# Expert-slot tail: write-back of unused slots from a filler source, output-buffer waits, and relocated token buffers at the start of the last pass

A Trainium2 kernel in raw Bass for eight cores, reviewed for correctness before it was run.

## The reference

~~~python
import numpy as np
import jax
import jax.numpy as jnp
def _softmax(x, axis=-1):
    return jax.nn.softmax(x, axis=axis)
def _gelu(x):
    return jax.nn.gelu(x, approximate=True)
def _silu(x):
    return jax.nn.silu(x)
def _sigmoid(x):
    return jax.nn.sigmoid(x)
def _layernorm(x, axis=-1, eps=1e-5):
    m = jnp.mean(x, axis=axis, keepdims=True)
    v = jnp.var(x, axis=axis, keepdims=True)
    return (x - m) / jnp.sqrt(v + eps)
def _scatter_add(tgt, idx, src, axis=0):
    return tgt.at[idx].add(src)
def _segment_sum(src, seg, n):
    return jax.ops.segment_sum(src, seg, n)
kernel_name = 'mk_sandwich_d1_jaxref_1024_4cd6b0'
def setup_inputs(seed: int = 0):
    np.random.seed(seed)
    _w = jnp.asarray
    def _L0_attn_setup():
        import jax, jax.numpy as jnp
        import numpy as np
        B, N, QD = (4, 4096, 1024)
        HEADS, DIM_HEAD = (8, 64)
        HID = HEADS * DIM_HEAD
        SCALE = DIM_HEAD ** (-0.5)
        key = jax.random.key(seed)
        ks = jax.random.split(key, 6)
        s_in = 1.0 / np.sqrt(QD)
        s_h = 1.0 / np.sqrt(HID)
        return {'x': jax.random.normal(ks[0], (B, N, QD), dtype=jnp.float32), 'Wq': jax.random.uniform(ks[1], (QD, HID), jnp.float32, -s_in, s_in), 'Wk': jax.random.uniform(ks[2], (QD, HID), jnp.float32, -s_in, s_in), 'Wv': jax.random.uniform(ks[3], (QD, HID), jnp.float32, -s_in, s_in), 'Wo': jax.random.uniform(ks[4], (HID, QD), jnp.float32, -s_h, s_h), 'bo': jax.random.uniform(ks[5], (QD,), jnp.float32, -s_h, s_h)}
    _L0_attn_in = _L0_attn_setup()
    def _L0_ffn_setup():
        import jax, jax.numpy as jnp
        import numpy as np
        TOP_K = 2
        key = jax.random.key(seed)
        ks = jax.random.split(key, 8)
        B, S, D = (2, 2048, 1024)
        N_r, N_s = (16, 2)
        u = jax.random.normal(ks[0], (B, S, D), dtype=jnp.float32)
        centroids = jax.random.normal(ks[1], (N_r, D), dtype=jnp.float32)
        expert_biases = jnp.zeros((N_r,), dtype=jnp.float32)
        Wr = jax.random.normal(ks[2], (N_r, D, D), dtype=jnp.float32) * (1.0 / np.sqrt(D))
        br = jax.random.normal(ks[3], (N_r, D), dtype=jnp.float32) * 0.01
        Ws = jax.random.normal(ks[4], (N_s, D, D), dtype=jnp.float32) * (1.0 / np.sqrt(D))
        bs = jax.random.normal(ks[5], (N_s, D), dtype=jnp.float32) * 0.01
        return {'u': u, 'centroids': centroids, 'expert_biases': expert_biases, 'Wr': Wr, 'br': br, 'Ws': Ws, 'bs': bs}
    _L0_ffn_in = _L0_ffn_setup()
    _d = {
        "L0_attn_x": _L0_attn_in["x"],
        "L0_attn_Wq": _L0_attn_in["Wq"],
        "L0_attn_Wk": _L0_attn_in["Wk"],
        "L0_attn_Wv": _L0_attn_in["Wv"],
        "L0_attn_Wo": _L0_attn_in["Wo"],
        "L0_attn_bo": _L0_attn_in["bo"],
        "L0_ffn_centroids": _L0_ffn_in["centroids"],
        "L0_ffn_expert_biases": _L0_ffn_in["expert_biases"],
        "L0_ffn_Wr": _L0_ffn_in["Wr"],
        "L0_ffn_br": _L0_ffn_in["br"],
        "L0_ffn_Ws": _L0_ffn_in["Ws"],
        "L0_ffn_bs": _L0_ffn_in["bs"],
    }
    _x0 = _d["L0_attn_x"]
    _d["L0_attn_x"] = jax.random.normal(jax.random.fold_in(jax.random.key(seed), 1), (8, 4096, 1024), dtype=_x0.dtype)
    del _x0
    return _d
def reference(L0_attn_x, L0_attn_Wq, L0_attn_Wk, L0_attn_Wv, L0_attn_Wo, L0_attn_bo, L0_ffn_centroids, L0_ffn_expert_biases, L0_ffn_Wr, L0_ffn_br, L0_ffn_Ws, L0_ffn_bs):
    def _L0_attn_ref(x, Wq, Wk, Wv, Wo, bo):
        import jax, jax.numpy as jnp
        import numpy as np
        B, N, QD = (4, 4096, 1024)
        HEADS, DIM_HEAD = (8, 64)
        HID = HEADS * DIM_HEAD
        SCALE = DIM_HEAD ** (-0.5)
        b, n, _ = x.shape
        q = x @ Wq
        k = x @ Wk
        v = x @ Wv
        def split_heads(t):
            return t.reshape(b, n, HEADS, DIM_HEAD).transpose(0, 2, 3, 1)
        q = split_heads(q)
        k = split_heads(k)
        v = split_heads(v)
        q = jax.nn.softmax(q, axis=-2) * SCALE
        k = jax.nn.softmax(k, axis=-1)
        context = jnp.einsum('bhdn,bhen->bhde', k, v)
        out = jnp.einsum('bhde,bhdn->bhen', context, q)
        out = out.transpose(0, 3, 1, 2).reshape(b, n, HID)
        return out @ Wo + bo
    def _L0_ffn_ref(u, centroids, expert_biases, Wr, br, Ws, bs):
        import jax, jax.numpy as jnp
        import numpy as np
        TOP_K = 2
        N_r = centroids.shape[0]
        N_s = Ws.shape[0]
        raw_scores = jnp.einsum('bsd,ed->bse', u, centroids)
        s = jax.nn.softmax(raw_scores + expert_biases, axis=-1)
        topk_vals, topk_idx = jax.lax.top_k(s, TOP_K)
        g_topk = jnp.sum(jax.nn.one_hot(topk_idx, N_r, dtype=s.dtype) * topk_vals[..., None], axis=-2)
        xe = jnp.einsum('bsd,eod->bseo', u, Wr) + br
        routed = jnp.einsum('bse,bseo->bso', g_topk, xe)
        shared = (jnp.einsum('bsd,eod->bso', u, Ws) + jnp.sum(bs, axis=0)) / N_s
        return u + routed + shared
    x = L0_attn_x
    x = x + _layernorm(_L0_attn_ref(_layernorm(x, axis=-1), L0_attn_Wq, L0_attn_Wk, L0_attn_Wv, L0_attn_Wo, L0_attn_bo), axis=-1)
    x = x + _layernorm(_L0_ffn_ref(_layernorm(x, axis=-1), L0_ffn_centroids, L0_ffn_expert_biases, L0_ffn_Wr, L0_ffn_br, L0_ffn_Ws, L0_ffn_bs), axis=-1)
    return x
~~~

## The kernel before

This version passed the check below.

Parts that the change does not touch are left out, as marked.

~~~python
from contextlib import contextmanager
import numpy as np
import ml_dtypes
import concourse.bass as bass
import concourse.mybir as mybir
from concourse.bass_utils import run_bass_kernel_spmd
F32 = mybir.dt.float32
BF16 = mybir.dt.bfloat16
U32 = mybir.dt.uint32
I32 = mybir.dt.int32
AF = mybir.ActivationFunctionType
ALU = mybir.AluOpType
AX = mybir.AxisListType
N_CORES = 8
NTOK = 4096
D = 1024
P = 128
NT = NTOK // P
NG = NT // 4
HEADS = 8
DH = 64
HID = 512
SCALE = DH ** -0.5
NE = 16
NSH = 2
EPS = 1e-5
CAP = NTOK // P
SURE = 2 * NTOK // P
NSLOT = 2 * NTOK // P + NE - 1
NU = 13
RES = 13
PRE = (1, 2, 4, 6, 8, 10, 12, 14)
BATCHES = [(4 * b, 4) for b in range(7)] + [(28, 2), (30, 2)]
NB = len(BATCHES)
QTR = 2 * D
WSZ = 8 * D
HALF = WSZ // 2
class Queues:
    def __init__(self):
        self.lists = {k: [] for k in "PVAGS"}
        self.count = {}
        self.token = {}
        self.sem = {}
        self.seen = {}
        self.now = None
    def own(self, eng, fn):
# ... lines 47 to 53 left out
    def wait(self, e, *key):
        chan, value = self.token[key]
        mark = (self.now, chan)
        if self.seen.get(mark, 0) < value:
            self.seen[mark] = value
            e.wait_ge(self.sem[chan], value)
    def emit(self, eng, e):
        self.now = eng
        for fn, chan, step in self.lists[eng]:
# ... lines 63 to 65 left out
            if chan != eng:
                for one in done:
                    one.then_inc(self.sem[chan], 16)
            else:
                if done is not None:
                    done.then_inc(self.sem[chan], 1)
@contextmanager
def from_table(nc, e, prefix, tab, row, cols):
    first = nc.next_id()
    regs = [e.alloc_register(f"row{row}_{c}_{first}") for c, _ in cols]
# ... lines 76 to 86 left out
def build_nc():
    nc = bass.Bass("TRN2", target_bir_lowering=False)
    def ext(name, shape, dt=F32):
        return nc.dram_tensor(name, shape, dt, kind="ExternalInput").ap()
# ... lines 91 to 96 left out
    cen = ext("cen", [P, 8 * NE])
    ebi = ext("ebi", [P, NE])
    wr = ext("wr", [NE, P, WSZ])
    ws = ext("ws", [NSH, P, WSZ])
    brr = ext("brr", [NE, D])
    bss = ext("bss", [NSH, D])
    sq_in = ext("sq_in", [P, 4 * P], BF16)
    cst_in = ext("cst_in", [P, 80])
    out = nc.dram_tensor("out", [NTOK, D], F32, kind="ExternalOutput").ap()
    def internal(name, shape, dt):
        return nc.dram_tensor(name, shape, dt, kind="Internal").ap()
    wbf = internal("wbf", [NE + 1, P, WSZ], BF16)
    xd = internal("xd", [NE * NTOK, D], BF16)
    yr = internal("yr", [NSLOT * P, D], F32)
    gtd = internal("gtd", [NE + NSH, NTOK], BF16)
    size = 212736
    base, _ = nc.bump_sbuf(size, "left", align_bytes=128)
    AT = nc.alloc_sbuf_tensor_at
    def at(name, shape, dt, off):
        return AT(name, shape, dt, offset=base + off)
    XH = 0
    WB = 131072
    V8 = WB + 3 * 16384
    CN = V8 + 8192
    xh = [at(f"xh{t}", [P, D], F32, XH + t * 4096) for t in range(NT)]
    cur = [CN]
    def const(name, shape, dt):
        n = int(np.prod(shape[1:])) * (2 if dt == BF16 else 4)
        t = at(name, shape, dt, cur[0])
        cur[0] += (n + 31) // 32 * 32
        return t
    sq = const("sq", [P, 4 * P], BF16)
    eye = sq[:, 0:P]
    upper = sq[:, P:2 * P]
    ones = sq[:, 2 * P:3 * P]
    rows3 = sq[:, 3 * P:4 * P]
    ct = const("ct", [P, 8 * NE], BF16)
    ebr = const("ebr", [P, NE], F32)
    cst = const("cst", [P, 80], F32)
    iota16 = cst[:, 0:16]
    ebase = cst[:, 16:32]
    thr32 = cst[:, 32:64]
    thr5 = cst[:, 64:69]
    pcol = cst[:, 69:70]
    prep = cst[:, 71:80]
    ones16 = const("ones16", [P, 16], F32)
    epsc = const("epsc", [P, 1], F32)
    pos = const("pos", [P, 2 * NT], U32)
    gate = const("gate", [P, 2 * NT], F32)
    cA = const("cA", [P, NT], F32)
    nm2 = const("nm2", [P, NT], F32)
    rs2 = const("rs2", [P, NT], F32)
    nr2 = const("nr2", [P, NT], F32)
    eall = const("eall", [P, 2 * NT], F32)
    zidx = const("zidx", [P, NE], U32)
    tabi = const("tabi", [P, 6], I32)
    bn = [const(f"bn{i}", [P, 12], F32) for i in range(2)]
    ag = [const(f"ag{i}", [P, 8], F32) for i in range(2)]
    lv = [const(f"lv{i}", [P, 4], F32) for i in range(2)]
    rs = [const(f"rs{i}", [P, 4], F32) for i in range(2)]
    nmk = [const(f"nmk{i}", [P, 4], F32) for i in range(2)]
    gmk = const("gmk", [P, 4], F32)
    dmk = const("dmk", [P, 4], F32)
    alk = const("alk", [P, 4], F32)
    sgk = [const(f"sgk{i}", [P, 4], F32) for i in range(2)]
    ssb = const("ssb", [P, 4], F32)
    nqm = [const(f"nqm{i}", [P, 8], F32) for i in range(2)]
    qsm = [const(f"qsm{i}", [P, 8], F32) for i in range(2)]
    rq = [const(f"rq{i}", [P, 8], F32) for i in range(2)]
    fb = [const(f"fb{i}", [P, 4], F32) for i in range(2)]
    sml = [const(f"sml{i}", [P, 16], F32) for i in range(2)]
    RO = cur[0]
    s4 = const("s4", [P, 64], F32)
    mx = const("mx", [P, 32], F32)
    mi = const("mi", [P, 32], U32)
    d4 = const("d4", [P, 68], F32)
    e4 = const("e4", [P, 68], F32)
    mf = const("mf", [P, 8], F32)
    oh = [const(f"oh{i}", [P, 64], F32) for i in range(2)]
    Mc = const("Mc", [P, 80], BF16)
    M4 = const("M4", [P, 64], BF16)
    rt1 = const("rt1", [P, 64], F32)
    rt2 = const("rt2", [P, 64], F32)
    Gb = const("Gb", [P, 64], BF16)
    assert cur[0] - RO >= 2 * D
    sm4 = const("sm4", [P, 4], F32)
    posf = const("posf", [P, 8], F32)
    TM = (cur[0] + 127) // 128 * 128
    assert TM + 17408 <= size, TM
    OV = RES * 4096
    xr = [at(f"xr{i}", [P, D], F32, OV + i * 4096) for i in range(4)]
    hT = [at(f"hT{i}", [P, 8 * 512], BF16, OV + 16384 + i * 8192) for i in range(2)]
    hb = [at(f"hb{i}", [P, D], BF16, OV + 32768 + i * 2048) for i in range(2)]
    ekT = [at(f"ekT{c}", [P, 512], BF16, OV + 36864 + c * 1024) for c in range(4)]
    ek = [at(f"ek{i}", [P, 1024], BF16, OV + 40960 + i * 2048) for i in range(2)]
    vb = [at(f"vb{i}", [P, 512], BF16, OV + 45056 + i * 1024) for i in range(4)]
    wqb = at("wqb", [P, 8 * HID], BF16, WB + 16384)
    wkb = at("wkb", [P, 8 * HID], BF16, WB + 24576)
    wob = at("wob", [P, 4 * D], BF16, WB + 24576)
    wvb = at("wvb", [P, 8 * HID], BF16, V8)
    Mb = at("Mb", [P, 4 * D], BF16, V8)
    qs = [at(f"qs{i}", [P, HID], F32, TM + i * 2048) for i in range(2)]
    qe = [at(f"qe{i}", [P, HID], F32, TM + 4096 + i * 2048) for i in range(2)]
    qn = [at(f"qn{i}", [P, HID], BF16, TM + 8192 + i * 1024) for i in range(2)]
    Esb = at("Esb", [P, 512], F32, TM + 10240)
    ctx = at("ctx", [P, 512], BF16, TM + 12288)
    ctxT = at("ctxT", [P, 512], BF16, TM + 13312)
    bo3 = at("bo3", [P, D], BF16, TM + 14336)
    bof = at("bof", [P, D], F32, WB + 32768)
    wsa = at("wsa", [P, D], F32, OV + 49152)
    wsb = at("wsb", [P, D], F32, OV + 53248)
    wsc = at("wsc", [P, D], BF16, OV + 57344)
    stg = [at(f"stg{i}", [P, QTR], BF16, OV + 59392 + i * 4096) for i in range(4)]
    qT = [at(f"qT{t}", [P, HID], BF16, WB + (t * 1024 if t < 16 else 32768 + (t - 16) * 1024))
          for t in range(NT)]
    ub = [at(f"ub{i}", [P, D], BF16, (WB + 16384 if i < 8 else TM + 4096 - 16384) + i * 2048) for i in range(NU)]
    uT = [at(f"uT{i}", [P, D], BF16, TM + i * 2048) for i in range(2)]
    gts = at("gts", [NE, 512], BF16, TM + 16384)
    ypos = at("ypos", [P, 2 * NT], U32, TM + 16384)
    yf = at("yf", [P, 2 * NT], F32, TM + 16640)
    zero = at("zero", [P, D], BF16, WB + 32768)
    wfull = at("wfull", [P, 3 * WSZ], BF16, WB)
    xs = [at(f"xs{i}", [P, D], BF16, V8 + i * 2048) for i in range(4)]
    xsT = [at(f"xsT{i}", [P, D], BF16, TM + i * 2048) for i in range(2)]
    ro = [at(f"ro{i}", [P, D], F32, TM + 4096 + i * 4096) for i in range(3)]
    rr = [at(f"rr{i}", [P, D], F32, WB + (i * 4096 if i < 4 else 32768)) for i in range(5)]
    zo = [at(f"zo{i}", [P, D], F32, WB + 36864 + i * 4096) for i in range(2)]
    uT2 = [at(f"uT2_{i}", [P, D], BF16, WB + 45056 + i * 2048) for i in range(2)]
    gtx = [at(f"gtx{i}", [NE + NSH, NTOK // 4], BF16, V8 + i * 2048) for i in range(2)]
    acc = [at(f"acc{i}", [P, D], F32, TM + i * 4096) for i in range(3)]
    ub2 = [at(f"ub2_{i}", [P, D], BF16, (TM + 12288 if i < 2 else V8) + i * 2048) for i in range(4)]
    brx = at("brx", [NE + NSH, D], BF16, RO)
    assert TM + 17408 <= size, (TM, size)
    PA = nc.alloc_psum_tensor
    pa = [PA(f"pa{i}", [P, 1024], F32) for i in range(2)]
    pm = [pa[0][:, 0:512], pa[0][:, 512:1024], pa[1][:, 0:512], pa[1][:, 512:1024]]
    pT = [PA(f"pT{i}", [P, 1024], BF16) for i in range(2)]
    pkf = PA("pkf", [P, 1024], F32)
    pK = [pkf[:, i * 512:(i + 1) * 512].bitcast(BF16) for i in range(2)]
    n16p = pkf[:, NB % 2 * 512 + 128:NB % 2 * 512 + 144]
    last_row = []
    Q = Queues()
    put, wait = Q.put, Q.wait
    class Ring:
        def __init__(self, n):
            self.n, self.users, self.rel = n, {}, []
        def take(self, key, release):
            k = len(self.rel)
            prev = self.rel[k - self.n] if k >= self.n else None
            self.rel.append(release)
            self.users[key] = (k % self.n, prev)
        def bank(self, key):
            return self.users[key][0]
        def free(self, e, key):
            prev = self.users[key][1]
            if prev is not None:
                wait(e, *prev)
    rT = Ring(2)
    rM = Ring(4)
    def setup():
        put("S", ("sq",), lambda e: [e.dma_start(out=sq[:], in_=sq_in[:])], "d_sq")
        for t in range(8):
            X(t)
        def v0(e):
            e.memset(epsc[:], EPS)
            e.memset(ones16[:], 1.0)
            e.memset(Mc[:], 0.0)
            return e.memset(ctx[:], 0.0)
        put("V", ("set",), v0)
        put("G", ("wk",), lambda e: (wait(e, "X", 0), [e.dma_start(out=wkb[:], in_=wk[:])])[-1], "d_wk")
        put("G", ("wv",), lambda e: (wait(e, "X", 3), [e.dma_start(out=wvb[:], in_=wv[:])])[-1], "d_wv")
        put("G", ("wq",), lambda e: (wait(e, "wk"), [e.dma_start(out=wqb[:], in_=wq[:])])[-1], "d_wq")
    def tables_in(g):
        if g == 1:
            put("S", ("bof",), lambda e: [e.dma_start(out=bof[:], in_=bo[:])], "d_bof")
            put("S", ("cst",), lambda e: [e.dma_start(out=cst[:], in_=cst_in[:])], "d_cst")
            put("S", ("ebr",), lambda e: [e.dma_start(out=ebr[:], in_=ebi[:])], "d_ebr")
            put("G", ("ct",), lambda e: [e.dma_start(out=ct[:], in_=cen[:])], "d_ct")
        if g == 2:
            B3()
            half_rows()
    def xt(t):
        return xh[t] if t < RES else xr[t % 4]
    def X(t):
        def f(e):
            if t >= RES + 4:
                wait(e, "H", t - 4)
            if t >= 8:
                wait(e, "X", t - 8)
            if t == 4:
                wait(e, "wk")
            return [e.dma_start(out=xt(t)[:], in_=xin[t * P:(t + 1) * P, :])]
        put("S", ("X", t), f, f"d_x{t % 8}")
    def ST(t):
        g, i = divmod(t, 4)
        def f(e):
            wait(e, "X", t)
            if g >= 2:
                wait(e, "RS", g - 2)
            b = bn[t % 2]
            e.bn_stats(b[:, 0:6], xt(t)[:, 0:512])
            e.bn_stats(b[:, 6:12], xt(t)[:, 512:1024])
            e.drain()
            return e.bn_aggr(ag[g % 2][:, 2 * i:2 * i + 2], b[:, 0:12])
        put("V", ("ST", t), f)
    def RS(g):
        def f(e):
            wait(e, "ST", 4 * g + 3)
            if g >= 2:
                wait(e, "H", 4 * g - 5)
            if g == 0:
                wait(e, "set")
            a = ag[g % 2][:].rearrange("p (i c) -> p i c", c=2)
            e.activation(lv[g % 2][:].rearrange("p (i c) -> p i c", c=1), a[:, :, 1:2], AF.Ln, bias=epsc[:])
            e.drain()
            return e.activation(rs[g % 2][:], lv[g % 2][:], AF.Exp, scale=-0.5)
        put("A", ("RS", g), f)
    def H(t):
        g, i = divmod(t, 4)
        def f(e):
            wait(e, "RS", g)
            if t >= 2:
                wait(e, "TH", t - 2)
            return e.tensor_scalar(hb[t % 2][:], xt(t)[:], ag[g % 2][:, 2 * i:2 * i + 1],
                                   rs[g % 2][:, i:i + 1], ALU.subtract, ALU.mult)
        put("V", ("H", t), f)
    def TH(t):
        key = ("TH", t)
        rT.take(key, ("EH", t))
        def f(e):
            wait(e, "H", t)
            if t == 0:
                wait(e, "sq")
            rT.free(e, key)
            b = pT[rT.bank(key)]
            for k in range(8):
                m = e.transpose(b[:, k * P:(k + 1) * P], hb[t % 2][:, k * P:(k + 1) * P], eye)
            return m
        put("P", key, f)
    def EH(t):
        g, i = divmod(t, 4)
        def f(e):
            wait(e, "TH", t)
            if g >= 2:
                wait(e, "Q", 4 * (g - 2) + 3)
            o = hT[g % 2][:].rearrange("p (k n) -> p k n", k=8)[:, :, i * P:(i + 1) * P]
            return e.copy(o, pT[rT.bank(("TH", t))][:].rearrange("p (k n) -> p k n", k=8))
        put("A", ("EH", t), f)
    def K(g, c):
        key = ("K", g, c)
        rM.take(key, ("KE", g, c))
        def f(e):
            wait(e, "EH", 4 * g + 3)
            if g == 0:
                wait(e, "wk")
            rM.free(e, key)
            for k in range(8):
                m = e.matmul(pm[rM.bank(key)], wkb[:, k * HID + c * P:k * HID + (c + 1) * P],
                             hT[g % 2][:, k * 512:(k + 1) * 512], start=(k == 0), stop=(k == 7))
            return m
        put("P", key, f)
# ... lines 358 to 767 left out
    def X2(t):
        def f(e):
# ... lines 770 to 772 left out
            if t >= RES + 14:
                for q in range(4 * len(PRE) - 4, 4 * len(PRE)):
                    wait(e, "PS", q)
            return [e.dma_start(out=xh[t][:], in_=xin[t * P:(t + 1) * P, :])]
        put("S", ("X2", t), f, f"d_xx{t}")
    def W(t):
# ... lines 779 to 814 left out
    def Y(t):
        def f(e):
# ... lines 817 to 819 left out
            e.tensor_tensor(cA[:, t:t + 1], ag[t % 2][:, 0:1], rs[t % 2][:, 0:1], ALU.mult)
            e.scalar_tensor_tensor(xh[t][:], pa[t % 2][:], rs[t % 2][:, 0:1], xh[t][:], ALU.mult, ALU.add,
                                   accum_out=sml[t % 2][:, 0:1])
            e.drain()
# ... lines 824 to 827 left out
    def SQ(t):
        def f(e):
            wait(e, "Y", t)
            if t >= NU:
                wait(e, "SCAT", batch_of[t - NU])
                wait(e, "TU", t - NU)
            e.activation(un(t)[:], xh[t][:], AF.Square, bias=nm2[:, t:t + 1], accum_out=sml[t % 2][:, 1:2])
            e.drain()
            e.activation(sml[t % 2][:, 2:3], sml[t % 2][:, 1:2], AF.Ln, bias=epsc[:], scale=1.0 / D)
# ... lines 837 to 843 left out
    def U(t):
        def f(e):
            wait(e, "SQ", t)
            if t % 2:
                return e.tensor_scalar(un(t)[:], xh[t][:], nm2[:, t:t + 1], rs2[:, t:t + 1], ALU.add, ALU.mult)
            e.drain()
            return e.activation(un(t)[:], xh[t][:], AF.Identity, bias=nr2[:, t:t + 1], scale=rs2[:, t:t + 1])
        put("V" if t % 2 else "A", ("U", t), f)
    def TU(t):
# ... lines 853 to 1103 left out
    def tables():
# ... lines 1105 to 1111 left out
        T = s4[:, 16:32]
        S = s4[:, 32:48]
        A = s4[:, 48:64]
        B = d4[:, 0:16]
# ... lines 1116 to 1118 left out
        big = xsT[0][:].bitcast(F32)
        tf = at("tf", [P, 8], F32, TM + 15488)
        def zx(e):
            wait(e, "CN")
# ... lines 1123 to 1141 left out
        def tb(e):
# ... lines 1143 to 1192 left out
            dr()
            return e.tensor_copy(tabi[:], tf[:, 0:6])
        put("V", ("TB",), tb)
    def ZF(n):
# ... lines 1197 to 1241 left out
        return sum(m <= n and m % 3 == n % 3 for m in kind)
    def fetch(e, b, src, chan, part):
        for h in part:
            e.dma_start(out=wfull[:, b * WSZ + h * QTR:b * WSZ + (h + 1) * QTR],
                        in_=src[:, h * QTR:(h + 1) * QTR]).then_inc(Q.sem[f"{chan}{b}"], 16)
    def by_buffer(e, buf, one):
        with e.If_eq(buf, 0):
            one(0)
        with e.Else():
            with e.If_eq(buf, 1):
                one(1)
            with e.Else():
                one(2)
    def WL(j, h):
        def f(e):
            wait(e, "TB")
            wait(e, "MM2", j - 1)
            with from_table(nc, e, "Pool", tabi, j, ((2, NE - 1), (3, 2))) as ((reg, val), (buf, _)):
                with e.If_ne(reg, 0):
                    src = wr[bass.ds(val, 1), :, :].rearrange("a p c -> (a p) c")
                    by_buffer(e, buf, lambda b: fetch(e, b, src, "d_w", (2 * h, 2 * h + 1)))
        Q.own("G", f)
    def WH(j):
        def f(e):
            if j == 1:
                wait(e, "TB")
                for q in range(4 * len(PRE) - 4, 4 * len(PRE)):
                    wait(e, "PS", q)
                wait(e, "WSO", NG - 1)
            wait(e, "MM2", j - 1)
            with from_table(nc, e, "Pool", tabi, j, ((4, NE), (3, 2))) as ((reg, val), (buf, _)):
                with e.If_ne(reg, 0):
                    src = wbf[bass.ds(val, 1), :, :].rearrange("a p c -> (a p) c")
                    by_buffer(e, buf, lambda b: fetch(e, b, src, "d_v", range(4)))
        Q.own("G", f)
    xb = xd.rearrange("(b p) d -> b p d", p=P)
    def unless_last(e, buf, sem, dma):
        with e.If_ne(buf, 3):
            dma().then_inc(sem, 16)
        with e.Else():
            e.nop().then_inc(sem, 16)
    def XL(j):
        def f(e):
            if j == 0:
                wait(e, "TB")
                wait(e, "W", NT - 1)
                wait(e, "SCAT", NB - 2)
                wait(e, "SCAT", NB - 1)
            if j < NE:
                wait(e, "ZF", j)
            if j >= 4:
                wait(e, "TX2", j - 4)
            cols = ((5, NE * CAP - 1), (0, 3)) if j >= SURE else ((5, NE * CAP - 1),)
            with from_table(nc, e, "SP", tabi, j, cols) as regs:
                def dma():
                    rows = xb[bass.ds(regs[0][1], 1), :, :].rearrange("a p d -> (a p) d")
                    return e.dma_start(out=xs[j % 4][:], in_=rows)
                if j < SURE:
                    dma().then_inc(Q.sem[f"d_xl{j % 4}"], 16)
                else:
                    unless_last(e, regs[1][0], Q.sem[f"d_xl{j % 4}"], dma)
                return []
        put("S", ("XL", j), f, f"d_xl{j % 4}")
    def TX2(j):
        key = ("TX2", j)
        rT.take(key, ("EX", j))
        def f(e):
            wait(e, "XL", j)
            rT.free(e, key)
            for k in range(8):
                m = e.transpose(pT[rT.bank(key)][:, k * P:(k + 1) * P], xs[j % 4][:, k * P:(k + 1) * P], eye)
            return m
        put("P", key, f)
    def EX(j):
        def f(e):
            wait(e, "TX2", j)
            if j < 2:
                wait(e, "TB")
            if j >= 2:
                wait(e, "MM2", j - 2)
            if j >= SURE:
                wait(e, "EX", j - 2)
            b = pT[rT.bank(("TX2", j))]
            if j % 2:
                return e.tensor_copy(xsT[1][:], b[:])
            return e.copy(xsT[0][:], b[:])
        put("V" if j % 2 else "A", ("EX", j), f)
    def MM2(j):
        def f(e, o):
            wait(e, "EX", j)
            if j == 0:
                wait(e, "TB")
                wait(e, "Y", NT - 1)
            if j >= 2:
                wait(e, "EO", j - 2, o)
            return None
        def both(e, b, first):
            with e.If_ne(first, 0):
                for n in range(b, min(NE, j + 1), 3):
                    with e.If_eq(first, n + 1):
                        e.wait_ge(Q.sem[f"d_v{b}" if n in PRE else f"d_w{b}"], 64 * loads_until(n))
            for o in range(2):
                for k in range(8):
                    c = b * WSZ + k * D + o * 512
                    m = e.matmul(pa[j % 2][:, o * 512:(o + 1) * 512], xsT[j % 2][:, k * P:(k + 1) * P],
                                 wfull[:, c:c + 512], start=(k == 0), stop=(k == 7))
                m.then_inc(Q.sem["P"], 1)
        def f0(e):
            f(e, 0)
            f(e, 1)
            with from_table(nc, e, "PE", tabi, j, ((0, 3), (1, NE))) as ((buf, _), (first, _)):
                with e.If_eq(buf, 0):
                    both(e, 0, first)
                with e.Else():
                    with e.If_eq(buf, 1):
                        both(e, 1, first)
                    with e.Else():
                        both(e, 2, first)
        Q.count["P"] = Q.count.get("P", 0) + 1
        Q.token[("MM1", j)] = ("P", Q.count["P"])
        put("P", ("MM2", j), f0)
    def EO(j, o):
        def f(e):
            wait(e, "MM1" if o == 0 else "MM2", j)
            if j < 3:
                wait(e, "TB")
                wait(e, "SCAT", NB - 2)
                wait(e, "SCAT", NB - 1)
            else:
                wait(e, "YS", j - 3)
            s = slice(o * 512, (o + 1) * 512)
            if o == 0:
                return e.copy(ro[j % 3][:, s], pa[j % 2][:, s])
            return e.tensor_copy(ro[j % 3][:, s], pa[j % 2][:, s])
        put("A" if o == 0 else "V", ("EO", j, o), f)
    def YS(j):
        def f(e):
            wait(e, "EO", j, 0)
            wait(e, "EO", j, 1)
            return [e.dma_start(out=yr[j * P:(j + 1) * P, :], in_=ro[j % 3][:])]
        put("S", ("YS", j), f, f"d_ys{j % 3}")
    passed = []
    def PASS(j):
        def f(e):
            if not passed:
                seen = dict(Q.seen)
            else:
                seen = passed[0][2]
            reg = e.alloc_register(f"pass{j}")
            e.reg_load(reg, tabi[j:j + 1, 0:1])
            for o in range(2):
                wait(e, "EO", j - 2, o)
            branch = e.If_ne(reg, 3)
            branch.__enter__()
            passed.append((j, branch, seen, reg))
        Q.own("P", f)
    def PASSED():
        def f(e):
            total = Q.token[("MM2", NSLOT - 1)][1]
            while passed:
                j, branch, seen, reg = passed.pop()
                branch.__exit__(None, None, None)
                with e.Else():
                    e.matmul(pa[j % 2][:, 0:P], eye, eye, start=True, stop=True).then_inc(
                        Q.sem["P"], total - skipped_from[j])
                e.free_register(reg)
            Q.seen.clear()
            Q.seen.update(seen)
        Q.own("P", f)
    skipped_from = {}
    def experts():
        for n in range(4):
            ZF(n)
        LD0(1)
        for n in range(4, NE):
            ZF(n)
        LD0(2)
        for j in range(4):
            XL(j)
        TX2(0)
        EX(0)
        for j in range(NSLOT):
            if j >= SURE:
                skipped_from[j] = Q.count["P"]
                PASS(j)
            if j + 4 < NSLOT:
                XL(j + 4)
            if j + 1 < NSLOT:
                TX2(j + 1)
                EX(j + 1)
            MM2(j)
            EO(j, 0)
            EO(j, 1)
            YS(j)
            if j == 1:
                RW(NB - 1)
                TG(NB - 1)
                EG(NB - 1)
            if 5 <= j < 9:
                YP(j - 5)
            if j == 9:
                BR()
            if j + 1 < NSLOT:
                WL(j + 1, 0)
                WH(j + 1)
            if j >= 1:
                WL(j, 1)
        PASSED()
    def BR():
        def brx_f(e):
            wait(e, "YP", 3)
            return [e.dma_start(out=brx[0:NE, :], in_=brr[:])]
        put("G", ("BRX",), brx_f, "d_brx")
        put("G", ("BSX",), lambda e: [e.dma_start(out=brx[NE:NE + NSH, :], in_=bss[:])], "d_bsx")
    def slots_done(e):
        wait(e, "MM2", NSLOT - 1)
    def GT(c):
        def f(e):
            if c == 0:
                wait(e, "GD", NB - 1)
                wait(e, "HD")
                slots_done(e)
            if c >= 2:
                wait(e, "SH", 8 * (c - 1) - 1)
            return [e.dma_start(out=gtx[c % 2][:], in_=gtd[:, c * (NTOK // 4):(c + 1) * (NTOK // 4)])]
        put("S", ("GTX", c), f, f"d_gtx{c % 2}")
    def UR(t):
        def f(e):
            if t < 2:
                wait(e, "YS", NSLOT - 1)
                wait(e, "YS", NSLOT - 2)
                wait(e, "YS", NSLOT - 3)
            if t >= 4:
                wait(e, "SH", t - 4)
            elif t >= 2:
                slots_done(e)
            if t % 2 == 0:
                wait(e, "NR")
                return e.activation(ub2[t % 4][:], xh[t][:], AF.Identity, bias=nr2[:, t:t + 1], scale=rs2[:, t:t + 1])
            return e.tensor_scalar(ub2[t % 4][:], xh[t][:], nm2[:, t:t + 1], rs2[:, t:t + 1], ALU.add, ALU.mult)
        put("V" if t % 2 else "A", ("UR", t), f)
    def TS(t):
        key = ("TS", t)
        rT.take(key, ("ES", t))
        def f(e):
            wait(e, "UR", t)
            rT.free(e, key)
            for k in range(8):
                m = e.transpose(pT[rT.bank(key)][:, k * P:(k + 1) * P], ub2[t % 4][:, k * P:(k + 1) * P], eye)
            return m
        put("P", key, f)
    def ES(t):
        def f(e):
            wait(e, "TS", t)
            if t == 0:
                slots_done(e)
            if t >= 2:
                wait(e, "SH", t - 2)
            return e.activation(uT2[t % 2][:], pT[rT.bank(("TS", t))][:], AF.Copy, scale=0.5)
        put("A", ("ES", t), f)
    def SH(t):
        def f(e):
            wait(e, "ES", t)
            if t == 0:
                e.wait_ge(Q.sem["d_v1"], 64 * loads_until(NE))
                wait(e, "BRX")
                wait(e, "BSX")
                wait(e, "EO", NSLOT - 1, 0)
                wait(e, "EO", NSLOT - 1, 1)
            if t >= 2:
                wait(e, "C1", t - 2)
            if t % 8 == 0:
                wait(e, "GTX", t // 8)
            for o in range(2):
                b = pa[t % 2][:, o * 512:(o + 1) * 512]
                e.matmul(b, gtx[t // 8 % 2][:, t % 8 * P:(t % 8 + 1) * P], brx[:, o * 512:(o + 1) * 512],
                         start=True, stop=False)
                e.matmul(b, eye, ub2[t % 4][:, o * 512:(o + 1) * 512], start=False, stop=False)
                for k in range(8):
                    m = e.matmul(b, uT2[t % 2][:, k * P:(k + 1) * P],
                                 wfull[:, WSZ + k * D + o * 512:WSZ + k * D + (o + 1) * 512],
                                 start=False, stop=(k == 7))
            return m
        put("P", ("SH", t), f)
    def RG(t, k):
        n = 2 * t + k
        def f(e):
            if n == 0:
                slots_done(e)
                for j in range(NSLOT - 3, NSLOT):
                    wait(e, "YS", j)
            if n >= 5:
                wait(e, "C2" if (n - 5) % 2 else "C1", (n - 5) // 2)
            c = col(t, k)
            return [e.indirect_dma_start(
                out=rr[n % 5][:], out_offset=None, in_=yr[:],
                in_offset=bass.IndirectOffsetOnAxis(ap=ypos[:, c:c + 1], axis=0),
                bounds_check=last_row[1], oob_is_err=False)]
        put("G", ("RG", t, k), f, f"d_rg{n % 5}")
    def CC(t):
        a = acc[t % 3]
        def f(e):
            wait(e, "SH", t)
            wait(e, "RG", t, 0)
            if t >= 3:
                wait(e, "O", t - 3)
            return e.scalar_tensor_tensor(a[:], rr[2 * t % 5][:], gate[:, col(t, 0):col(t, 0) + 1], pa[t % 2][:],
                                          ALU.mult, ALU.add)
        put("V", ("C1", t), f)
        def g(e):
            wait(e, "RG", t, 1)
            wait(e, "C1", t)
            if t >= 2:
                wait(e, "RF", t - 2)
            e.scalar_tensor_tensor(a[:], rr[(2 * t + 1) % 5][:], gate[:, col(t, 1):col(t, 1) + 1],
                                   a[:], ALU.mult, ALU.add, accum_out=sml[t % 2][:, 0:1])
            e.drain()
            return e.tensor_scalar(sml[t % 2][:, 1:2], sml[t % 2][:, 0:1], -1.0 / D, None, ALU.mult)
        put("V", ("C2", t), g)
    def RF(t):
        def f(e):
            wait(e, "C2", t)
            if t >= 2:
                wait(e, "O", t - 2)
            s = sml[t % 2]
            e.activation(pkf[:], acc[t % 3][:], AF.Square, bias=s[:, 1:2], accum_out=s[:, 2:3])
            e.drain()
            e.activation(s[:, 3:4], s[:, 2:3], AF.Ln, bias=epsc[:], scale=1.0 / D)
            e.drain()
            return e.activation(s[:, 4:5], s[:, 3:4], AF.Exp, scale=-0.5)
        put("A", ("RF", t), f)
    def BF(t):
        def g(e):
            wait(e, "RF", t)
            s = sml[t % 2]
            if t >= 2:
                wait(e, "Z", t - 2)
            return e.tensor_scalar(fb[t % 2][:, 0:1], s[:, 1:2], s[:, 4:5], cA[:, t:t + 1], ALU.mult, ALU.subtract)
        put("V", ("BF", t), g)
    def Z(t):
        def f(e):
            wait(e, "BF", t)
            if t >= 2:
                wait(e, "OUT", t - 2)
            return e.activation(zo[t % 2][:], xh[t][:], AF.Identity, bias=fb[t % 2][:, 0:1])
        put("A", ("Z", t), f)
    def O(t):
        def g(e):
            wait(e, "Z", t)
            return e.scalar_tensor_tensor(zo[t % 2][:], acc[t % 3][:], sml[t % 2][:, 4:5], zo[t % 2][:],
                                          ALU.mult, ALU.add)
        put("V", ("O", t), g)
        def h(e):
            wait(e, "O", t)
            return [e.dma_start(out=out[t * P:(t + 1) * P, :], in_=zo[t % 2][:])]
        put("S", ("OUT", t), h, f"d_o{t % 2}")
    def last_pass():
        def nr(e):
            wait(e, "SQ", NT - 1)
            return e.tensor_tensor(nr2[:], nm2[:], rs2[:], ALU.mult)
        put("V", ("NR",), nr)
        for c in range(2):
            GT(c)
        for t in range(2):
            RG(t, 0)
            RG(t, 1)
# ... lines 1608 to 1639 left out
    def half_rows():
        hv = at("hv", [NSH, 512], BF16, TM + 16384)
        def f(e):
            wait(e, "set")
# ... lines 1644 to 1658 left out
    for name in Q.count:
        Q.sem[name] = nc.alloc_semaphore("s_" + name)
    with nc.Block() as block:
        @block.sync
        def _(e):
            Q.emit("S", e)
        @block.gpsimd
        def _(e):
            for name, n in (("list", NE * NTOK), ("slot", NSLOT * P)):
                last_row.append(e.alloc_register("last_" + name))
                e.reg_mov(last_row[-1], n - 1)
# ... lines 1670 to 1693 left out
def kernel(L0_attn_x, L0_attn_Wq, L0_attn_Wk, L0_attn_Wv, L0_attn_Wo,
# ... lines 1695 to 1721 left out
    nc = build_nc()
    in_maps = [dict(com, xin=np.ascontiguousarray(x[b])) for b in range(N_CORES)]
    res = run_bass_kernel_spmd(nc, in_maps, core_ids=list(range(N_CORES)))
    return np.stack([r["out"] for r in res.results], axis=0)
~~~

## The change

The tail of the expert loop is shortened. A slot past `SURE` that the routing table marks unused no longer waits for its two `EO` copies. Its rows of `yr` are filled straight from a finished `xh` tile, so the whole DRAM buffer is still written before the gather. `ub2[0]` and `ub2[1]` move onto dead `xs` space, so the first two `UR` steps need only the last expert matmul and not the last stores. The `ub2` pair that takes over the third `ro` buffer waits for the stores.

~~~diff
--- before.py
+++ after.py
@@ -223,9 +223,9 @@
     zo = [at(f"zo{i}", [P, D], F32, WB + 36864 + i * 4096) for i in range(2)]
     uT2 = [at(f"uT2_{i}", [P, D], BF16, WB + 45056 + i * 2048) for i in range(2)]
     gtx = [at(f"gtx{i}", [NE + NSH, NTOK // 4], BF16, V8 + i * 2048) for i in range(2)]
     acc = [at(f"acc{i}", [P, D], F32, TM + i * 4096) for i in range(3)]
-    ub2 = [at(f"ub2_{i}", [P, D], BF16, (TM + 12288 if i < 2 else V8) + i * 2048) for i in range(4)]
+    ub2 = [at(f"ub2_{i}", [P, D], BF16, (V8 + 4096 if i < 2 else TM + 8192) + i * 2048) for i in range(4)]
     brx = at("brx", [NE + NSH, D], BF16, RO)
     assert TM + 17408 <= size, (TM, size)
     PA = nc.alloc_psum_tensor
     pa = [PA(f"pa{i}", [P, 1024], F32) for i in range(2)]
@@ -1368,18 +1368,32 @@
                 wait(e, "SCAT", NB - 2)
                 wait(e, "SCAT", NB - 1)
             else:
                 wait(e, "YS", j - 3)
+            if j >= SURE:
+                wait(e, "EO", j - 3, o)
             s = slice(o * 512, (o + 1) * 512)
             if o == 0:
                 return e.copy(ro[j % 3][:, s], pa[j % 2][:, s])
             return e.tensor_copy(ro[j % 3][:, s], pa[j % 2][:, s])
         put("A" if o == 0 else "V", ("EO", j, o), f)
     def YS(j):
         def f(e):
-            wait(e, "EO", j, 0)
-            wait(e, "EO", j, 1)
-            return [e.dma_start(out=yr[j * P:(j + 1) * P, :], in_=ro[j % 3][:])]
+            def rows():
+                wait(e, "EO", j, 0)
+                wait(e, "EO", j, 1)
+                return e.dma_start(out=yr[j * P:(j + 1) * P, :], in_=ro[j % 3][:])
+            if j < SURE:
+                return [rows()]
+            seen = dict(Q.seen)
+            with from_table(nc, e, "SP", tabi, j, ((0, 3),)) as ((buf, _),):
+                with e.If_ne(buf, 3):
+                    rows().then_inc(Q.sem[f"d_ys{j % 3}"], 16)
+                with e.Else():
+                    e.dma_start(out=yr[j * P:(j + 1) * P, :], in_=xh[j - SURE][:]).then_inc(Q.sem[f"d_ys{j % 3}"], 16)
+            Q.seen.clear()
+            Q.seen.update(seen)
+            return []
         put("S", ("YS", j), f, f"d_ys{j % 3}")
     passed = []
     def PASS(j):
         def f(e):
@@ -1466,15 +1480,14 @@
             return [e.dma_start(out=gtx[c % 2][:], in_=gtd[:, c * (NTOK // 4):(c + 1) * (NTOK // 4)])]
         put("S", ("GTX", c), f, f"d_gtx{c % 2}")
     def UR(t):
         def f(e):
-            if t < 2:
-                wait(e, "YS", NSLOT - 1)
-                wait(e, "YS", NSLOT - 2)
-                wait(e, "YS", NSLOT - 3)
             if t >= 4:
                 wait(e, "SH", t - 4)
             elif t >= 2:
+                for j in range(NSLOT - 3, NSLOT):
+                    wait(e, "YS", j)
+            else:
                 slots_done(e)
             if t % 2 == 0:
                 wait(e, "NR")
                 return e.activation(ub2[t % 4][:], xh[t][:], AF.Identity, bias=nr2[:, t:t + 1], scale=rs2[:, t:t + 1])
~~~

## The check

The check is the build for the chip, then a run in the instruction-level simulator with its race detector on. The run must end, and the outputs must be finite and agree with the reference within bounds. The ways it can end:

A. it passes
B. a data race: two accesses to the same memory (SBUF, PSUM or DRAM) that nothing orders, a PSUM bank conflict among them
C. a semaphore race: a wait that different increments can meet, or an increment or clear that is not ordered with a wait and can change what the wait sees
D. deadlock or hang: instructions wait on each other for ever, whether the build finds the cycle, the simulator stops, or the run times out
E. NaN or inf turns up in an output or on the way
F. wrong values: finite, but they differ from the reference by more than the check allows
G. a read of memory that was never written or still holds another tile's data, or an access out of bounds
H. the build refuses the kernel: no space, an operand or instruction that the hardware rules do not allow, or a check of the builder such as low-precision accumulation
I. the chip stops the program with an error

## The review, before the run

**Setting.** `SURE` is 64 and `NSLOT` is 79. Used slots number the sum of ceil(n_e/128) over 16 experts, typically about 72. Take L = 71 as the last used slot, so slots 72 to 78 are unused. `PASS` skips work only on PE. ScalarE and VectorE still run every `EO`, with every wait.

**Store semaphores `d_ys0..2` (least trusted).**
- Before the change, `YS(j)` waited for `EO(j)`, and `EO(j)` waited for `YS(j-3)`. At most one store was therefore in flight per semaphore, and `YS(j)` could not increment before both `EO(j,o)` waits had passed.
- The new `Else` branch issues `e.dma_start(... in_=xh[j - SURE][:])` and increments `d_ys{j % 3}` with no wait at all.
- What SP knows when it reaches `YS(72)`: `XL(76)` waited for `TX2(72)`, which PE executed before `PASS(72)`. `YS(71)` waited for `EO(71)`, hence `YS(68)` is done. Nothing on SP covers `YS(69)`, `YS(70)` or `YS(71)`.
- `YS(72)` shares `d_ys0` with `YS(69)`. `EO(72,o)` waits for `YS(69)`, the 24th store there, value 384. The filler's 16 is not ordered after that wait.
- `YS(74)` is sharper. It shares `d_ys2` with `YS(71)`, also value 384, and `EO(74,o)` waits for 384 before overwriting `ro[2]`, which `YS(71)` is reading.
- SP issues `YS(71)` to `YS(74)` almost back to back. Only table reads and `XL` nops lie between them, because PE's single bump has satisfied all later `TX2` waits. A 512 KiB store takes microseconds.
- The Trainium skill's DMA page says two DMAs in flight on one semaphore let a wait pass on the later one's early completions, and that one queue does not order completions. The same holds between fillers: `YS(75)` against `YS(72)`, and so on.
- The kernel elsewhere avoids this: `X(t)` has `wait(e, "X", t - 8)` for its eight semaphores, and `X2` has one semaphore per tile.
- The added `wait(e, "EO", j - 3, o)` orders the two `EO` writes on their own engine. It does not order the stores.

**Waits at the end.** `UR(2)`, `UR(3)` and `RG` wait for `YS(76..78)`, with totals 416, 416 and 432. Those values need every store, so the gather from `yr` is covered.

**`ub2[2..3]` on `ro[2]`.** They start at TM+12288 and TM+14336. `UR(2)` on ScalarE overlaps the half written by `EO(77,0)`, also ScalarE. `UR(3)` and `EO(77,1)` are both on VectorE. A filler `YS(77)` no longer implies `EO(77)` is complete. On ScalarE, `ES(0)` closes this through `TS(0)` if it precedes `UR(2)`, but that order is in omitted lines. On VectorE it depends on whether `C1(0)` precedes `UR(3)`. This is a second, later doubt.

**`ub2[0..1]` on `xs[2..3]`.** `slots_done` follows every executed `TX2`, each of which waited for its `XL`. Unused slots issue a nop and no load. `gtx` ends at V8+4096, so it does not overlap. Safe.

**`acc` on `xsT`, `ro[0]`, `ro[1]`.** `C1` waits for `SH`, and `SH(0)` waits for both `EO(78)` halves. Safe.

**Filler source.** `xh[0..14]` is final before routing ends, and SP waited for `TB` in `XL(0)`. Nothing shown writes `xh` afterwards. Data are finite, and shape and dtype match `yr`.

**Control and counts.** Both branches add exactly 16 and return `[]`, as `XL` does. `Q.seen` is saved and restored, so a wait inside one branch is not assumed by later code. The fillers wait for nothing, so no dependency cycle appears. `from_table` is used as in `XL`.

**Numerics.** Unused rows of `yr` should not be selected by `ypos`, so filler values should not reach the output.

The probable first report is a semaphore wait in `EO` that either of two unordered stores can satisfy. A detector that names only the memory conflict would report `ro` instead.

A 12%, B 15%, C 66%, D 2%, E 1%, F 2%, G 1%, H 1%, I 0%.

Forecast: C

## The result

The version failed with a semaphore race.

~~~text
SemaphoreRace: SP (I-1619) increments semaphore 169:s_d_ys0 from 400 to 416 and is not ordered after DVE (I-33811)'s wait for it >= 400, which can be met by SP (I-1554) (incremented it to 400) and also by this update: on hardware the wait may pass after either.
~~~

## The repair

A later version passed the same check. Against the failing version:

~~~diff
--- before.py
+++ after.py
@@ -1370,36 +1370,38 @@
             else:
                 wait(e, "YS", j - 3)
             if j >= SURE:
                 wait(e, "EO", j - 3, o)
             s = slice(o * 512, (o + 1) * 512)
             if o == 0:
                 return e.copy(ro[j % 3][:, s], pa[j % 2][:, s])
             return e.tensor_copy(ro[j % 3][:, s], pa[j % 2][:, s])
         put("A" if o == 0 else "V", ("EO", j, o), f)
+    def ys(j):
+        return f"d_ys{j % 3}" if j < SURE else f"d_ye{j}"
     def YS(j):
         def f(e):
             def rows():
                 wait(e, "EO", j, 0)
                 wait(e, "EO", j, 1)
                 return e.dma_start(out=yr[j * P:(j + 1) * P, :], in_=ro[j % 3][:])
             if j < SURE:
                 return [rows()]
             seen = dict(Q.seen)
             with from_table(nc, e, "SP", tabi, j, ((0, 3),)) as ((buf, _),):
                 with e.If_ne(buf, 3):
-                    rows().then_inc(Q.sem[f"d_ys{j % 3}"], 16)
+                    rows().then_inc(Q.sem[ys(j)], 16)
                 with e.Else():
-                    e.dma_start(out=yr[j * P:(j + 1) * P, :], in_=xh[j - SURE][:]).then_inc(Q.sem[f"d_ys{j % 3}"], 16)
+                    e.dma_start(out=yr[j * P:(j + 1) * P, :], in_=xh[j - SURE][:]).then_inc(Q.sem[ys(j)], 16)
             Q.seen.clear()
             Q.seen.update(seen)
             return []
-        put("S", ("YS", j), f, f"d_ys{j % 3}")
+        put("S", ("YS", j), f, ys(j))
     passed = []
     def PASS(j):
         def f(e):
             if not passed:
                 seen = dict(Q.seen)
             else:
                 seen = passed[0][2]
             reg = e.alloc_register(f"pass{j}")
             e.reg_load(reg, tabi[j:j + 1, 0:1])
~~~

## Which parts matter

Each of these was run through the same check:

- only the part of the repair at lines 1379 to 1379 (from `def YS(j):`) of the failing version: failed with a semaphore race, as before
- the repair without its part at lines 1390 to 1392 (from `rows().then_inc(Q.sem[f"d_ys{j % 3}"], 16)`) of the failing version: deadlocked ("DeadlockException: Deadlock detected! / simulate(): machine quiescent with 5 timeline(s) still parked — deadlock: /   core 0 I-14104: parked on SemWait { wait: SyncWait { sync_type: semaphore, id: 114, ant_name: Some("s_P"), wait_mode: sem_ge_imm, wait_value: Some(535), wait_reg: None }, receive_overhead_ns: 8 }")

## Why

**The count.** `YS(j)` with j a multiple of 3 adds 16 to `d_ys0`. `YS(0)` takes it to 16, so `YS(72)`, the 25th, takes it to 400 and `YS(75)`, the 26th, to 416. The message therefore names `YS(75)` as the late increment and `YS(72)` as the one that should meet the wait. A DVE wait for 400 is the `wait(e, "YS", j - 3)` of `EO(75, 1)`, because `EO(j, 1)` runs on VectorE.

**The missing order.** In the earlier kernel `YS(75)` began with `wait(e, "EO", j, 0)` and `wait(e, "EO", j, 1)`. Its increment therefore came after both `EO(75)` waits for 400 had passed. The change keeps those waits only inside `rows()`. The branch for an unused slot is

`e.dma_start(out=yr[j * P:(j + 1) * P, :], in_=xh[j - SURE][:]).then_inc(Q.sem[f"d_ys{j % 3}"], 16)`

and it waits for nothing. The report fits slot 75 taking this branch, since the other branch would have ordered SP after that DVE wait. Nothing earlier on SP helps: at j = 75 no `XL(j + 4)` remains, and `YS(74)` before it reaches back, among the stores, at most to `YS(71)`, through `EO(74)`. So `YS(72)` and `YS(75)` can be in flight together on one semaphore, and the wait for 400 can pass on a mixture of the two.

**The repair.** Every slot from `SURE` on gets its own semaphore, `d_ye{j}`, which receives one increment of 16 and is waited for at 16. The waits for `YS(61)` to `YS(63)` stay on the old semaphores, which then stop at 336, 336 and 352. No wait of `EO` can be met by another store any more, so this cures the fault in those waits and does not merely quiet the check. The filler still waits for nothing, and no longer needs to for the semaphore's sake.

**Which parts count.** The helper `ys` alone fails as before, because nothing uses it. With `put("S", ("YS", j), f, ys(j))` but the increments left on `d_ys`, the run deadlocks. Waiters then look for 16 on `d_ye{j}`, which nobody increments. The helper, both `then_inc` lines and the `put` line belong together. The `ub2` move and the added `wait(e, "EO", j - 3, o)` stay in the passing version, so neither had to be undone to remove this race. Restoring the `EO` waits in the filler branch should also remove it (not run), at the price of the shortening.

**Not settled.** Whether slot 72 was used is not shown. The absence of an earlier report for 72 to 74 suggests that 75 was the first unused slot, but does not prove it. After the repair, `RG` waits for `YS(76)` to `YS(78)` on separate semaphores. That no longer counts in the earlier stores, as the shared totals did. The check passed with these waits.

## On a chip

Yes, it could do harm. The Trainium skill's page "DMA: Bandwidth & Descriptors" says that with two DMAs in flight on one semaphore a wait can pass before the first has landed. If slot 72 is a used slot, `EO(75, o)` could then overwrite `ro[0]` while `YS(72)` still reads it, and wrong rows would go into `yr`; if 72 is itself a filler it reads `xh`, and that overwrite does not touch its source.

## The review in hindsight

The forecast was right. The step that decided it was to ask what SP knows when it reaches the filler: "Nothing on SP covers `YS(69)`, `YS(70)` or `YS(71)`", set against the totals that the `EO` waits need. The review took 71 as the last used slot for illustration. The tool reported the pair it listed last, `YS(75)` against `YS(72)`, at 400.

Two points need a note. The review calls that pair "between fillers", which follows from its assumed last used slot of 71; nothing shown says that slot 72 was unused in the run, and the lack of an earlier report suggests the opposite. Its remark under "Waits at the end" that the totals "need every store" is true of the failing version. It rests on the shared semaphores, which the repair removes for these slots.

## What to carry to other kernels

When a store is allowed to skip its waits, look at its semaphore increment as well as at its data: the waits may also have kept one DMA in flight per semaphore. For every rotating semaphore, count the value each wait needs and ask whether the next increment can be issued before that wait has passed. If it can, and its issuer has not waited for the earlier increment either, give each store that may be in flight its own semaphore or make the later store wait, and check again every later wait that counted earlier stores through the shared total. Change the increments and the semaphore the waiters look up together, since changing what the waiters look up without the increments deadlocked here.
